# A change to a kernel

A Trainium2 kernel in raw Bass. Each change is traced through the code before it is run; then its result is given, and at the end why.

## The inputs

From the reference program:

~~~python
kernel_name = 'mk_cond_seq_d4_seqx_r8_38a781'
~~~

The reference program's inputs, by name, type and shape:

~~~text
x: float32 [32, 128, 144]
cond_1152: float32 [32, 144]
L0_cond_w_adaln: float32 [144, 864]
L0_cond_b_adaln: float32 [864]
L0_cond_w_qkv: float32 [144, 432]
L0_cond_b_qkv: float32 [432]
L0_cond_w_proj: float32 [144, 144]
L0_cond_b_proj: float32 [144]
L0_cond_w_gate: float32 [144, 4]
L0_cond_w1: float32 [4, 144, 576]
L0_cond_b1: float32 [4, 576]
L0_cond_w2: float32 [4, 576, 144]
L0_cond_b2: float32 [4, 144]
L1_cond_W_qkv: float32 [144, 432]
L1_cond_b_qkv: float32 [432]
L1_cond_W_proj: float32 [144, 144]
L1_cond_b_proj: float32 [144]
L1_cond_W_fc1: float32 [144, 576]
L1_cond_b_fc1: float32 [576]
L1_cond_W_fc2: float32 [576, 144]
L1_cond_b_fc2: float32 [144]
L1_cond_W_ada: float32 [144, 864]
L1_cond_b_ada: float32 [864]
L2_cond_g1: float32 [1]
L2_cond_g2: float32 [1]
L2_cond_qkv_w: float32 [432, 144]
L2_cond_qkv_b: float32 [432]
L2_cond_qg: float32 [1]
L2_cond_kg: float32 [1]
L2_cond_proj_w: float32 [144, 144]
L2_cond_proj_b: float32 [144]
L2_cond_fc1_w: float32 [576, 144]
L2_cond_fc1_b: float32 [576]
L2_cond_fc2_w: float32 [144, 576]
L2_cond_fc2_b: float32 [144]
L2_cond_ada_w: float32 [864, 144]
L2_cond_ada_b: float32 [864]
L3_cond_qkv_w: float32 [144, 432]
L3_cond_qkv_b: float32 [432]
L3_cond_proj_w: float32 [144, 144]
L3_cond_proj_b: float32 [144]
L3_cond_fc1_w: float32 [144, 576]
L3_cond_fc1_b: float32 [576]
L3_cond_fc2_w: float32 [576, 144]
L3_cond_fc2_b: float32 [144]
L3_cond_ada_w: float32 [144, 864]
L3_cond_ada_b: float32 [864]
~~~

## The kernel

This version passes the check below. Parts that the changes do not touch are left out, as marked.

~~~python
import math
from contextlib import ExitStack
import concourse.bass as bass
from concourse import mybir
F32 = mybir.dt.float32
F32R = mybir.dt.float32r
BF16 = mybir.dt.bfloat16
I32 = mybir.dt.int32
ALU = mybir.AluOpType
ACT = mybir.ActivationFunctionType
AX = mybir.AxisListType
B, T, C = 32, 128, 144
H, D = 16, 9
HID = 576
E = 4
L = 4
G = 4
NG = B // G
TG = G * T
CM = 128
CR_CH = C - CM
REM = 4 * CR_CH + 2
QK_ROWS = 96
QK_DIMS = QK_ROWS // H
# ... lines 25 to 36 stand in the diff
MAGIC = 0x5F3759DF
FC1_OF = [E * KT, KT, KT, KT]
Y_OF = [E * 2, 2, 2, 2]
SH1, SC1, SH2, SC2 = range(4)
def build(nc, io):
    ctx = ExitStack()
    with ctx:
        def sb(name, shape, dt=F32):
            return ctx.enter_context(nc.sbuf_tensor(name, shape, dt))
        def sem(name):
            return ctx.enter_context(nc.semaphore(name))
        X = sb("X", [T, B, C])
        ident = sb("ident", [128, 128])
        maskf = sb("maskf", [TB, 2, T])
        maskb = sb("maskb", [TB, 2, T], BF16)
# ... lines 52 to 54 left out
        g12 = sb("g12", [128, 2])
        mhalf = sb("mhalf", [128, G])
        si = sb("si", [128, B])
# ... lines 58 to 69 stand in the diff
        modr = sb("modr", [REM - 2, L, 4, B])
        gbuf = sb("gbuf", [T, 2, G, C])
        stat = sb("stat", [T, G, 6])
# ... lines 73 to 75 left out
        xr = sb("xr", [T, 2, G, 4, CR_CH])
        hT = sb("hT", [CM, 2, TG])
        hmod = sb("hmod", [REM - 2, TG])
        hhi = sb("hhi", [REM - 2, TG], F32R)
# ... lines 80 to 86 stand in the diff
        V = sb("V", [T, 2, G, VW])
        OT = sb("OT", [128, 2, 512])
        rec = sb("rec", [T, 2, H])
        On = sb("On", [T, G, C])
        Onr = sb("Onr", [T, G, 4, CR_CH])
        OnT = sb("OnT", [CM, TG])
        ohi = sb("ohi", [REM - 2, TG], F32R)
        onr = sb("onr", [REM, TG], F32R)
# ... lines 95 to 98 left out
        rank = sb("rank", [T, G, E])
        cmpb = sb("cmpb", [T, G, E])
        lmax = sb("lmax", [T, G])
        ebase = sb("ebase", [T, G, E])
        cw = sb("cw", [T, G, E])
        csum = sb("csum", [T, G])
        ss = sb("ss", [T, G, 2 * H])
        rs = sb("rs", [T, G, 2 * H])
        rt = sb("rt", [T, G, 2 * H])
# ... lines 108 to 117 stand in the diff
            .rearrange("p (a k n) -> p a k n", a=4, k=4)
        NST = 4
        stage = hid[:].rearrange("p k t -> p (k t)")[0:REM, 0:NST * HID].rearrange("p (s n) -> p s n", s=NST)
        bank = [ctx.enter_context(nc.psum_tensor(f"bank{i}", [128, 512], F32)) for i in range(8)]
        qk_scr = nc.dram_tensor("qk_scr", [2, 2, 3, D, H, TG], BF16, kind="Internal").ap()
        tok_scr = nc.dram_tensor("tok_scr", [2, 2, G, 3, D, H, T], BF16, kind="Internal").ap()
        v_scr = nc.dram_tensor("v_scr", [2, G, D, H, T], F32, kind="Internal").ap()
        gate_scr = nc.dram_tensor("gate_scr", [L, 2, B, C], F32, kind="Internal").ap()
        q_c, q_x0, q_x1, q_w0 = sem("q_c"), sem("q_x0"), sem("q_x1"), sem("q_w0")
# ... lines 127 to 132 stand in the diff
        q_vw, q_vr, q_mask = sem("q_vw"), sem("q_vr"), sem("q_mask")
        q_m = [sem("q_m0"), sem("q_m1")]
        q_g = [sem("q_g0"), sem("q_g1")]
        s_ada, s_ht, s_hr, s_qk, s_qt = sem("s_ada"), sem("s_ht"), sem("s_hr"), sem("s_qk"), sem("s_qt")
        s_v, s_sm, s_mt, s_st, s_pv = sem("s_v"), sem("s_sm"), sem("s_mt"), sem("s_st"), sem("s_pv")
        s_ot, s_otok, s_ont, s_onr, s_pj = sem("s_ot"), sem("s_otok"), sem("s_ont"), sem("s_onr"), sem("s_pj")
        s_fc1, s_y, s_lg, s_vt = sem("s_fc1"), sem("s_y"), sem("s_lg"), sem("s_vt")
        a_si, a_gt, a_ht, a_p1, a_qt = sem("a_si"), sem("a_gt"), sem("a_ht"), sem("a_p1"), sem("a_qt")
        a_sq, a_exp, a_v, a_ot, a_ont = sem("a_sq"), sem("a_exp"), sem("a_v"), sem("a_ot"), sem("a_ont")
        a_gelu, a_vt = sem("a_gelu"), sem("a_vt")
        d_set, d_wa, d_ws, d_mod, d_stat = sem("d_set"), sem("d_wa"), sem("d_ws"), sem("d_mod"), sem("d_stat")
        d_mv, d_xn, d_hm, a_ha, d_hr = sem("d_mv"), sem("d_xn"), sem("d_hm"), sem("a_ha"), sem("d_hr")
        d_r1, d_p2, d_sm, d_mt, d_rec = sem("d_r1"), sem("d_p2"), sem("d_sm"), sem("d_mt"), sem("d_rec")
        d_on, a_oa, d_onr, d_gate, d_ss = sem("d_on"), sem("a_oa"), sem("d_onr"), sem("d_gate"), sem("d_ss")
        d_nw, d_qn, d_top, d_cw, d_y = sem("d_nw"), sem("d_qn"), sem("d_top"), sem("d_cw"), sem("d_y")
        d_rep, d_xr, a_ox = sem("d_rep"), sem("d_xr"), sem("a_ox")
        g_zero, g_set, g_ra, g_rb, g_rc = sem("g_zero"), sem("g_set"), sem("g_ra"), sem("g_rb"), sem("g_rc")
# ... lines 150 to 167 stand in the diff
        def _(sp):
# ... lines 169 to 182 stand in the diff
            sp.dma_start(ident[:], io.ident).then_inc(q_c, 16)
            sp.dma_start(masks[:], io.masks).then_inc(q_c, 16)
            sp.dma_start(maskf[:], io.block_mask).then_inc(q_c, 16)
            for i, a in enumerate(io.gains):
                sp.dma_start(gains[:, i:i + 1], a.unsqueeze(0).to_broadcast([128, 1])).then_inc(q_c, 16)
            sp.dma_start(ada[:, 0, :], io.ada_w[0][0:CM, :]).then_inc(q_ada[0], 16)
            sp.dma_start(adar[0:CR_CH, 0, :], io.ada_w[0][CM:C, :]).then_inc(q_ada[0], 16)
            sp.dma_start(adar[CR_CH:CR_CH + 1, 0, :], io.ada_b[0].unsqueeze(0)).then_inc(q_ada[0], 16)
            xv = io.x.rearrange("b t c -> t b c")
            sp.dma_start(X[:, 0:2 * G, :], xv[:, 0:2 * G, :]).then_inc(q_x0, 16)
            sp.dma_start(wqkv[:, 0, :], io.qkv_w[0][0:CM, :]).then_inc(q_w0, 16)
            sp.dma_start(wproj[:, 0, :], io.proj_w[0][0:CM, :]).then_inc(q_w0, 16)
            for i in range(NEAR):
                load_chunk(i)
            for l in range(1, L):
                sp.dma_start(ada[:, l, :], io.ada_w[l][0:CM, :]).then_inc(q_ada[l], 16)
                sp.dma_start(adar[0:CR_CH, l, :], io.ada_w[l][CM:C, :]).then_inc(q_ada[l], 16)
                sp.dma_start(adar[CR_CH:CR_CH + 1, l, :], io.ada_b[l].unsqueeze(0)).then_inc(q_ada[l], 16)
# ... lines 201 to 205 left out
            for i in range(NEAR, NST + NEAR):
                load_chunk(i)
            def far_weights():
                for l in range(1, L):
# ... lines 210 to 222 stand in the diff
                             gate_scr[l, w, bass.ds(G * g, G), :].rearrange("b c -> (b c)").unsqueeze(0)
                             .to_broadcast([T, G * C])).then_inc(q_g[p], 16)
            def write_parts(l, n, p):
                for m in range(3):
# ... lines 227 to 229 left out
                    for side in range(2):
                        a = max(0, QK_DIMS * m - D * side)
# ... lines 232 to 234 left out
                        r0 = H * (a + D * side) - QK_ROWS * m
                        src = parts[r0:r0 + H * (b - a), m]
                        if l < 3:
                            sp.dma_start(qk_scr[p, side, :, a:b].rearrange("a d h t -> (d h) a t"), src).then_inc(q_w, 16)
                            continue
                        for part in range(3):
                            sp.dma_start(tok_scr[p, side, :, part, a:b].rearrange("b d h t -> (d h) b t"),
                                         src[:, part].rearrange("r (b t) -> r b t", b=G)).then_inc(q_w, 16)
                if l == 3:
# ... lines 244 to 250 stand in the diff
                for s in range(2):
                    r0 = 64 * s
                    for part in range(3):
                        rows = (3 - part) * D
# ... lines 255 to 272 stand in the diff
                if l == 3:
                    sp.wait_ge(s_v, CR + 2 * n)
# ... lines 275 to 302 stand in the diff
                write_parts(l, n0, 0)
# ... lines 304 to 327 stand in the diff
                n1 = 16 * l + 8
                load_gates(l, 1, 0, 0, n1)
                def step(g, p):
                    if l == L - 1:
                        sp.wait_ge(g_x, CR + 2 * (n1 + g + 1))
                        sp.dma_start(io.out.rearrange("b t c -> t b c")[:, bass.ds(G * g, G), :],
                                     X[:, bass.ds(G * g, G), :]).then_inc(q_out, 16)
                with sp.Fori(0, 3) as i:
                    load_gates(l, 1, 2 * i + 1, 1, n1 + 2 * i + 1)
                    step(2 * i, 0)
                    load_gates(l, 1, 2 * i + 2, 0, n1 + 2 * i + 2)
                    step(2 * i + 1, 1)
                load_gates(l, 1, 7, 1, n1 + 7)
                step(6, 0)
                step(7, 1)
            far_weights()
# ... lines 344 to 350 stand in the diff
        @block.tensor
        def _(pe):
            for x in (s_ada, s_ht, s_hr, s_qk, s_qt, s_v, s_sm, s_mt, s_st, s_pv, s_ot, s_otok, s_ont, s_onr,
                      s_pj, s_fc1, s_y, s_lg, s_vt):
                pe.sem_inc(x, CR)
            def layer_mods(l):
# ... lines 357 to 369 left out
                for k, col in enumerate((2 * C, 5 * C)):
                    pe.matmul(bank[o + 2][0:B, C * k:C * k + C], si[:], ada[:, l, col:col + C], start=True, stop=False)
                    mm = pe.matmul(bank[o + 2][0:B, C * k:C * k + C], sir[:], adar[:, l, col:col + C],
                                   start=False, stop=True)
                mm.then_inc(s_ada, 1)
            def t_main(n1, p, o):
                pe.wait_ge(d_xn, CR + 4 * (n1 + 1))
                for b in range(G):
                    mm = pe.transpose(bank[o][:, T * b:T * b + T], xn[:, p, b, 0:CM], ident[:])
# ... lines 379 to 396 left out
            def q_and_k(l, n, n1, p, where):
                if l == 2:
                    pe.wait_ge(a_qt, CR + 4 * (n - 16 + 1))
                    pe.wait_ge(d_qn, CR + 8 * (n - 16 + 1))
                    for m, o in where:
                        if o == 2:
                            pe.wait_ge(d_r1, CR + 3 * n + m)
                        for b in range(G):
                            mm = pe.transpose(bank[o][0:QK_ROWS, T * b:T * b + T],
# ... lines 406 to 422 left out
            def values(l, p, q):
                if l == 3:
                    for i in range(H // 2):
                        mm = pe.transpose(bank[3 + q][:, G * D * i:G * D * i + G * D],
                                          vT[:, H // 2 * q + i:H * T:H], ident[0:G * D, 0:G * D])
                    mm.then_inc(s_v, 1)
                    return
                for b in (2 * q, 2 * q + 1):
                    out = bank[3 + q][:, C * (b % 2):C * (b % 2) + C]
# ... lines 432 to 449 stand in the diff
                pe.wait_ge(d_mt, CR + u)
                pe.transpose(bank[7][:].bitcast(BF16)[0:H, 0:T], negm[:, up, :], identb[:]).then_inc(s_mt, 1)
# ... lines 452 to 459 stand in the diff
                if c % 2 == 0:
                    pe.wait_ge(a_ot, CR + 2 * nb - 1 + c // 2)
# ... lines 462 to 466 left out
                for i in range(4):
                    h = 4 * c + i
                    mm = pe.matmul(bank[6 - c // 2][32 * i:32 * i + 32, T * (c % 2):T * (c % 2) + T], V[:, p, b, VS * h:VS * h + 32],
                                   prob[:, c, T * i:T * i + T], start=True, stop=True)
                mm.then_inc(s_pv, 1)
            def to_tokens(nb, par):
                pe.wait_ge(a_ot, CR + 2 * (nb + 1))
                pe.wait_ge(d_on, CR + nb)
                for c in range(4):
                    mm = pe.transpose(bank[7][:, T * c:T * c + T], OT[:, par, T * c:T * c + T], ident[:])
                mm.then_inc(s_otok, 1)
            def turn_back(n):
                pe.wait_ge(d_on, CR + 4 * (n + 1))
                for b in range(G):
                    mm = pe.transpose(bank[7][:, T * b:T * b + T], On[:, b, 0:CM], ident[:])
                mm.then_inc(s_ont, 1)
                pe.wait_ge(a_ox, CR + n + 1)
                pe.sem_inc(alone, 1)
                for b in range(G):
                    mm = pe.transpose(bank[6][0:REM - 2, T * b:T * b + T],
# ... lines 487 to 505 left out
            def attention(l):
# ... lines 507 to 554 left out
                pe.wait_ge(q_m[0], 16 * (2 * n0 + 1))
                for c in range(2):
                    scores(l, 16 * n0 + c, 0, 0, c)
                def step(g, p, f1, nxt):
                    n, n1 = n0 + g, m0 + g
                    weigh.n, weigh.gates = n, 2 * n1
                    pair = g // 2 if isinstance(g, int) else step.i
                    for j in range(G):
                        nb = 4 * n + j
                        for c in range(4):
                            K = 4 * nb + c
                            if c < 2 or j < G - 1 or nxt:
                                if c == 2:
                                    pe.wait_ge(q_m[(j + 1) % 2], 16 * (2 * n + (j + 1) // 2 + 1))
# ... lines 569 to 571 left out
                            weigh(K, nb, j, p, c)
                            if c == 2 and l < 3 and (j < 2 or nxt):
                                if j == 0:
                                    pe.wait_ge(d_gate, CR + 2 * n1)
# ... lines 576 to 583 stand in the diff
                            elif nxt:
                                scores_for_max(l, 4 * n + ahead, ahead - G, 1 - p, cm)
                            if j == 0 and c == 3 and f1:
# ... lines 587 to 595 left out
                            if c == 3 and j > 0:
                                if l < 3 and (j < 2 or nxt):
                                    pe.wait_ge(d_mt, CR + nb + 3)
# ... lines 599 to 604 left out
                    if nxt:
                        pe.wait_ge(d_sm, CR + 4 * (4 * n + 6) + 2)
# ... lines 607 to 612 left out
                    if nxt and l == 3:
                        if f1:
                            pe.wait_ge(a_vt, CR + 2 * (n - 24 + 3))
# ... lines 616 to 631 left out
                step(6, 0, False, True)
                step(7, 1, False, False)
            def mlp(l):
# ... lines 635 to 641 stand in the diff
                pe.wait_ge(d_onr, CR + n_last)
                def first(e, f0):
                    for m in range(KT):
                        rows = min(128, HID - 128 * m)
                        cols = slice(128 * m, 128 * m + rows)
                        k = fc1_slot(l, e)
                        out = bank[2 + m % 3][0:rows, :]
# ... lines 649 to 655 left out
                def second(e, f0, y0, n1):
                    k = fc1_slot(l, e)
                    for q in range(2):
# ... lines 659 to 662 left out
                        for b in (2 * q, 2 * q + 1):
                            out = bank[5 + q][:, C * (b % 2):C * (b % 2) + C]
                            for t in range(KT):
                                if q == 0 and b == 0:
                                    pe.wait_ge(a_gelu, CR + f0 + t + 1)
                                rows = 128 if t < KT - 1 else TAIL + 1
                                mm = pe.matmul(out, hid[0:rows, t, T * b:T * b + T], wfc2[0:rows, k, t, :],
# ... lines 670 to 707 left out
        def _(act):
# ... lines 709 to 711 left out
            def mod_main(l, which, g, p, n1, o):
                act.wait_ge(s_ht, CR + n1 + 1)
                for b in range(G):
                    at = bass.ds(G * g + b, 1)
# ... lines 716 to 718 left out
            def round_rem(n1):
                act.wait_ge(d_hm, CR + 4 * (n1 + 1))
                act.wait_ge(d_hr, CR + n1)
                act.activation(hhi[:], hmod[:], ACT.Copy).then_inc(a_ha, 1)
            def part1(l, n, q_reuse, tiles=range(3), bank_of=lambda m: m):
                for m in tiles:
# ... lines 725 to 727 left out
                    act.activation(parts[:, m, 0, :], bank[bank_of(m)][0:QK_ROWS, :], ACT.Copy).then_inc(a_p1, 1)
            def values_t_out(n, q_reuse):
                for m, rows in enumerate(TOK_V):
# ... lines 731 to 737 stand in the diff
                    act.wait_ge(s_qt, CR + r + 1)
                    act.wait_ge(d_ss, CR + r - 1)
                    act.activation(sq[:, b % 2, :], bank[o][:, 0:2 * C], ACT.Square).then_inc(a_sq, 1)
                    act.activation(qs[:, b, :], bank[o][:, 0:2 * C], ACT.Copy).then_inc(a_qt, 1)
            def values_out(l, n, p, q):
                act.wait_ge(s_v, CR + 2 * n + q + 1)
                if l == 3:
                    out = V[:, p, :, VS * H // 2 * q:VS * H // 2 * (q + 1)].rearrange("t b (h e) -> t b h e", e=VS)
                    act.activation(out[:, :, :, 0:D], bank[3 + q][:, 0:2 * C].rearrange("t (h b d) -> t b h d", b=G, d=D),
                                   ACT.Copy).then_inc(a_v, 1)
# ... lines 748 to 751 left out
            def attention(l):
# ... lines 753 to 765 left out
                def weighed_out(nb, par, half):
                    act.wait_ge(s_pv, CR + 4 * nb + 2 * half + 2)
# ... lines 768 to 773 stand in the diff
                    act.activation(prob[:, c, :], bank[c % 2][:], ACT.Exp, scale=scale).then_inc(a_exp, 1)
                for c in range(2):
                    weights(16 * n0 + c, c)
                def step(g, p, f1, nxt):
                    n, n1 = n0 + g, m0 + g
                    for j in range(G):
                        nb = 4 * n + j
                        for c in range(4):
                            if c < 2 or j < G - 1 or nxt:
                                weights(4 * nb + c + 2, (c + 2) % 4)
                            if c == 2:
# ... lines 785 to 790 stand in the diff
                                mod_main(l, 0, g + 2, p, n1 + 2, 2)
                            if f1 and l != 2 and (j, c) in ((2, 1), (3, 0)):
# ... lines 793 to 798 left out
                    if nxt and l < 3:
# ... lines 800 to 807 left out
                    act.activation(OnT[:], bank[7][:], ACT.Copy).then_inc(a_ont, 1)
                    act.wait_ge(s_onr, CR + n + 1)
                    act.wait_ge(d_onr, CR + n)
                    act.activation(ohi[:], bank[6][0:REM - 2, :], ACT.Copy).then_inc(a_oa, 1)
# ... lines 812 to 823 left out
            def mlp(l):
                m0 = 16 * l + 8
                func = ACT.Gelu if l == 3 else ACT.Gelu_apprx_tanh
# ... lines 827 to 833 stand in the diff
                        y0 = y_base[l] + Y_OF[l] * g + 2 * e
                        for m in range(KT):
                            rows = min(128, HID - 128 * m)
                            act.wait_ge(s_fc1, CR + f0 + m + 1)
                            if m == 0:
                                act.wait_ge(s_y, CR + y0)
                            act.activation(hid[0:rows, m, :], bank[2 + m % 3][0:rows, :], func) \
                                .then_inc(a_gelu, 1)
                        if e == 0 and nxt:
                            mod_main(l, 1, g + 1, 1 - p, m0 + g + 1, 0)
                            round_rem(m0 + g + 1)
                with act.Fori(0, 3) as i:
                    step(2 * i, 0, True)
                    step(2 * i + 1, 1, True)
                step(6, 0, True)
                step(7, 1, False)
            act.wait_ge(q_c, 16 * 9)
            act.activation(si[:], si[:], ACT.Silu).then_inc(a_si, 1)
            act.activation(sir[0:CR_CH], sir[0:CR_CH], ACT.Silu).then_inc(a_si, 1)
            for l in range(L):
                act.wait_ge(s_ada, CR + l + 1)
# ... lines 855 to 858 left out
            for l in range(L):
                attention(l)
                mlp(l)
        @block.vector
        def _(dve):
            for x in (d_set, d_wa, d_ws, d_mod, d_stat, d_mv, d_xn, d_hm, d_hr, d_r1, d_p2, d_sm, d_mt, d_rec,
                      d_on, d_onr, d_gate, d_ss, d_nw, d_qn, d_top, d_cw, d_y, d_rep, d_xr):
                dve.sem_inc(x, CR)
            def split_chunk(i):
# ... lines 868 to 877 stand in the diff
                                         ALU.mult, ALU.add).then_inc(d_ws, 1)
            def stats(l, which, g, p, n1):
# ... lines 880 to 1143 left out
            def replicate(l):
                dve.wait_ge(q_ada[l], 48)
                dve.wait_ge(s_ada, CR + l - 1)
                for a, src in ((0, ada[:, l, :]), (1, adar[:, l, :])):
                    rows = src.shape[0]
                    src = src.rearrange("p (w s c) -> p w s c", w=2, s=3)
                    for w in range(2):
                        out = ada4[0:rows, 2 * (l % 2) + a, 2 * w:2 * w + 2, :].rearrange("p s (r c) -> p s r c", r=4)
                        ins = dve.tensor_copy(out, src[:, w, 0:2, CM:C].unsqueeze(2).to_broadcast([rows, 2, 4, CR_CH]))
                ins.then_inc(d_rep, 1)
            def take_mods(l):
                o = 3 * (l % 2)
                dve.wait_ge(s_ada, CR + l + 1)
                for out, src in ((modm[:, l], bank[o][:, 0:4 * B]), (modr[:, l], bank[o + 1][0:REM - 2, 0:4 * B])):
                    out = out.rearrange("c (w s) b -> c w s b", s=2)
                    src = src.rearrange("c (w s b) -> c w s b", s=2, b=B)
                    dve.tensor_copy(out[:, :, 0, :], src[:, :, 0, :])
                    ins = dve.tensor_scalar(out[:, :, 1, :], src[:, :, 1, :], 1.0, None, ALU.add)
                ins.then_inc(d_mod, 1)
            dve.memset(sir[:], 1.0).then_inc(d_set, 1)
            dve.memset(mhalf[:], -0.5)
            dve.memset(hr[REM - 2:REM].bitcast(F32), 1.0)
            dve.memset(onr[REM - 2:REM].bitcast(F32), 1.0)
# ... lines 1167 to 1169 left out
            dve.tensor_scalar(g12[:], gains[:, 0:2], float(C) ** 0.5, None, ALU.mult).then_inc(d_set, 1)
            replicate(0)
            for i in range(NEAR):
                split_chunk(i)
            for l in range(L):
# ... lines 1175 to 1193 stand in the diff
            for x in (g_zero, g_set, g_ra, g_rb, g_rc, g_rd, g_rs, g_p3, g_x, g_ew):
                pool.sem_inc(x, CR)
# ... lines 1196 to 1250 left out
            def mlp(l):
                m0 = 16 * l + 8
                def step(g, p, nxt):
                    if nxt:
                        norm_factor(l, 1, 1 - p, m0 + g + 1)
                    if l == 0:
                        pool.wait_ge(d_top, CR + 2 * g + 2)
                        pool.tensor_tensor(cw[:], ebase[:], lg[:], ALU.pow).then_inc(g_ew, 1)
                    add_to_x(g, m0 + g)
                norm_factor(l, 1, 0, m0)
                with pool.Fori(0, 3) as i:
                    step(2 * i, 0, True)
                    step(2 * i + 1, 1, True)
                step(6, 0, True)
                step(7, 1, False)
            pool.memset(V[:], 0.0).then_inc(g_zero, 1)
            pool.memset(ebase[:], math.e)
# ... lines 1268 to 1273 stand in the diff
                mlp(l)
class Inputs:
    pass
def kernel(**inputs):
# ... lines 1278 to 1282 left out
    def put(name, a):
        a = np.ascontiguousarray(a)
        arrays["in_" + name] = a
        return nc.dram_tensor("in_" + name, list(a.shape), F32, kind="ExternalInput").ap()
# ... lines 1287 to 1289 left out
    io = Inputs()
    io.x = given("x")
    io.cT = given("cond_1152", turned=True)
    io.ident = put("ident", np.eye(128, dtype=np.float32))
# ... lines 1294 to 1296 left out
    io.masks = put("masks", masks)
    own = np.arange(T)[None, :] // H == np.arange(TB)[:, None]
    io.block_mask = put("block_mask", np.stack([np.where(own, 0.0, MASK), own], axis=1).astype(np.float32))
    io.gains = [given("L2_cond_" + x) for x in ("g1", "g2", "qg", "kg")]
    ada = [("L0_cond_w_adaln", "L0_cond_b_adaln"), ("L1_cond_W_ada", "L1_cond_b_ada"),
           ("L2_cond_ada_w", "L2_cond_ada_b"), ("L3_cond_ada_w", "L3_cond_ada_b")]
    qkv = [("L0_cond_w_qkv", "L0_cond_b_qkv"), ("L1_cond_W_qkv", "L1_cond_b_qkv"),
           ("L2_cond_qkv_w", "L2_cond_qkv_b"), ("L3_cond_qkv_w", "L3_cond_qkv_b")]
    proj = [("L0_cond_w_proj", "L0_cond_b_proj"), ("L1_cond_W_proj", "L1_cond_b_proj"),
            ("L2_cond_proj_w", "L2_cond_proj_b"), ("L3_cond_proj_w", "L3_cond_proj_b")]
    fc1 = [("L1_cond_W_fc1", "L1_cond_b_fc1"), ("L2_cond_fc1_w", "L2_cond_fc1_b"), ("L3_cond_fc1_w", "L3_cond_fc1_b")]
# ... lines 1308 to 1321 left out
    ada, qkv, proj = pairs(ada, 2), qkv_pairs(qkv), pairs(proj, 2)
    fc1, fc2 = pairs(fc1, 1), pairs(fc2, 1)
    w1, b1, w2, b2 = (given("L0_cond_" + x) for x in ("w1", "b1", "w2", "b2"))
# ... lines 1325 to 1327 left out
    io.ada_w, io.ada_b = [w for w, _ in ada], [b for _, b in ada]
    io.qkv_w, io.proj_w = [w for w, _ in qkv], [w for w, _ in proj]
    io.gate_w = given("L0_cond_w_gate")
# ... lines 1331 to 1335 left out
    io.rest = rest
    io.mlp = lambda k: (fc1[k][0], fc2[k][0], fc2[k][1])
    io.out = nc.dram_tensor("out", [B, T, C], F32, kind="ExternalOutput").ap()
# ... lines 1339 to 1341 left out
~~~

## The check

Each version is built for the chip and then run in the instruction-level simulator with its race detector on. The run must end, and the outputs must be finite and agree with the reference within bounds. A version can fail by a data race, a semaphore race, a deadlock, NaN or inf, wrong values, a read of memory that it has not written, or a refusal by the build. The simulator fills memory that was never written with NaN and refuses most reads of bytes that still belong to an earlier tile. The race detector takes semaphore waits and drains, with what follows from them, as order. Queue order serves between TensorE's matmuls and transposes, except in the row-tile case below; on another engine it does not order a compute instruction's write after an earlier compute instruction's read, whatever the distance. It also counts as data races, when nothing orders them, two engines on one PSUM bank and 32-partition quadrant, reads included; two matmuls from different row tiles of one tiling mode into one bank and quadrant; and two Pool instructions in which different Q7 cores both read or both write the same 16 partitions, the cores being counted from each operand's start partition. A wait on an engine's compute instruction covers its earlier compute instructions. Most reads of SBUF or PSUM bytes last written under another tensor's name are refused, padding included.

## Change 1, to the kernel above

~~~diff
--- before.py
+++ after.py
@@ -25,12 +25,12 @@
 KS = 6 * D
 TB = T // H
 TOK_V = [96, 48]
-TOK_KS = KS + TB
 MASK = -1e30
 KT = HID // 128 + 1
 TAIL = HID - 128 * (KT - 1)
 VS = D + 1
 VW = H * VS + 32
+BF16_ONES = 1.0 + 0x3F80 / 2 ** 23
 CR = 64
 LN_EPS = 1e-6
 RMS_EPS2 = 1e-24
@@ -58,12 +58,12 @@
         sir = sb("sir", [CR_CH + 1, B])
         wqkv = sb("wqkv", [CM, L, 3 * C])
         wproj = sb("wproj", [CM, L, C])
-        wfc1 = sb("wfc1", [CM, L + E - 1, HID])
-        wfc2 = sb("wfc2", [128, L + E - 1, KT, C])
+        wfc1 = sb("wfc1", [CM, E, HID])
+        wfc2 = sb("wfc2", [128, E, KT, C])
         wgate = sb("wgate", [CM, E])
         rqkv = sb("rqkv", [REM, L, 3 * C], F32R)
         rproj = sb("rproj", [REM, L, C], F32R)
-        rfc1 = sb("rfc1", [REM, L + E - 1, HID], F32R)
+        rfc1 = sb("rfc1", [REM, E, HID], F32R)
         rgate = sb("rgate", [REM - 2, E], F32R)
         wtmp = sb("wtmp", [REM, HID], F32R)
         modm = sb("modm", [CM, L, 4, B])
@@ -80,7 +80,8 @@
         hr = sb("hr", [REM, 2, TG], F32R)
         parts = sb("parts", [QK_ROWS, 3, 3, TG], BF16)
         res = sb("res", [QK_ROWS, 2, TG])
-        qk = sb("qk", [128, 2, 2, 8, TG], BF16)
+        qq = sb("qq", [128, 2, 2, 8, TG], BF16)
+        kk = sb("kk", [128, 2, 8, TG], BF16)
         negm = sb("negm", [T, 2, H], BF16)
         mT = sb("mT", [H, 2, T], BF16)
         prob = sb("prob", [T, 4, 512])
@@ -108,10 +109,10 @@
         hid_f = hid[:].rearrange("p k t -> p (k t)")
         qs = hid_f[:, 0:G * 2 * C].rearrange("t (b n) -> t b n", b=G)
         sq = hid_f[:, G * 2 * C:(G + 2) * 2 * C].rearrange("t (b n) -> t b n", b=2)
-        vt = wfc1[0:TOK_V[0], L - 1:L + 1, 0:TG]
+        vt = [wfc1[0:TOK_V[0], E - 1, 0:TG], wfc2[0:TOK_V[1], E - 1].rearrange("p k c -> p (k c)")[:, 0:TG]]
         vT = hid_f[0:G * D, 0:H * T]
         gsb = parts[0:B].rearrange("p m a t -> p (m a t)").bitcast(F32)[:, 0:L * 2 * C].rearrange("b (l n) -> b l n", l=L)
-        qk_f = qk[:].rearrange("p a b h t -> p (a b h t)").bitcast(F32)
+        qk_f = qq[:].rearrange("p a b h t -> p (a b h t)").bitcast(F32)
         ada = qk_f[:, 0:L * 6 * C].rearrange("p (l n) -> p l n", l=L)
         adar = qk_f[0:CR_CH + 1, L * 6 * C:2 * L * 6 * C].rearrange("p (l n) -> p l n", l=L)
         ada4 = qk_f[:, 2 * L * 6 * C:2 * L * 6 * C + 2 * 2 * 4 * 4 * CR_CH] \
@@ -127,6 +128,7 @@
         q_ada = [sem(f"q_ada{l}") for l in range(L)]
         q_w1 = sem("q_w1")
         q_st = [sem(f"q_st{i}") for i in range(NST)]
+        q_late, q_w2 = [sem(f"q_late{i}") for i in range(L - 1)], sem("q_w2")
         q_gs, q_out = sem("q_gs"), sem("q_out")
         q_w = sem("q_w")
         q_r = [[sem(f"q_r{p}{s}") for s in range(2)] for p in range(2)]
@@ -150,18 +152,24 @@
         g_rd, g_rs, g_p3, g_x, g_ew = sem("g_rd"), sem("g_rs"), sem("g_p3"), sem("g_x"), sem("g_ew")
         alone = sem("alone")
         block = ctx.enter_context(nc.Block())
-        chunks = [("qkv", l) for l in range(1)] + [("proj", 0), ("gate", 0)] + [("fc1", L - 1 + e) for e in range(E)]
+        chunks = [("qkv", 0), ("proj", 0), ("gate", 0)] + [("fc1", L - 1 + e) for e in range(E)]
         for l in range(1, L):
-            chunks += [("qkv", l), ("proj", l), ("fc1", l - 1)]
+            chunks += [("qkv", l), ("proj", l)]
         NEAR = 2
+        EARLY = len(chunks)
+        chunks += [("fc1", l - 1) for l in range(1, L)]
         WIDTH = {"qkv": 3 * C, "proj": C, "fc1": HID, "gate": E}
         SPLIT = {"qkv": rqkv, "proj": rproj, "fc1": rfc1}
+        def slot(what, k):
+            return k - (L - 1) if what == "fc1" and k >= L - 1 else k
+        def staged(i):
+            return i % NST if i < EARLY else i - EARLY
         def written(l, n):
             return 64 * (n + 1) if l < 3 else 64 * 24 + 192 * (n + 1 - 24)
         def read(l, pair):
             return 96 * (4 * l + pair + 1) if l < 3 else 96 * 12 + 144 * (pair + 1)
         def fc1_slot(l, e):
-            return L - 1 + e if l == 0 else l - 1
+            return e if l == 0 else l - 1
         fc1_base = [8 * sum(FC1_OF[:l]) for l in range(L + 1)]
         y_base = [8 * sum(Y_OF[:l]) for l in range(L + 1)]
         @block.sync
@@ -169,14 +177,15 @@
             def load_chunk(i):
                 what, k = chunks[i]
                 n = WIDTH[what]
-                if i >= NST:
+                done = q_st[i % NST] if i < EARLY else q_late[i - EARLY]
+                if NST <= i < EARLY:
                     sp.wait_ge(d_ws, CR + i - NST + 1)
                 src, bias = io.rest(what, k)
-                sp.dma_start(stage[0:4 * CR_CH, i % NST, 0:n], src.unsqueeze(0).to_broadcast([4, CR_CH, n])) \
-                    .then_inc(q_st[i % NST], 16)
+                sp.dma_start(stage[0:4 * CR_CH, staged(i), 0:n], src.unsqueeze(0).to_broadcast([4, CR_CH, n])) \
+                    .then_inc(done, 16)
                 if bias is not None:
-                    sp.dma_start(stage[4 * CR_CH:REM, i % NST, 0:n], bias.unsqueeze(0).to_broadcast([2, n])) \
-                        .then_inc(q_st[i % NST], 16)
+                    sp.dma_start(stage[4 * CR_CH:REM, staged(i), 0:n], bias.unsqueeze(0).to_broadcast([2, n])) \
+                        .then_inc(done, 16)
             sp.dma_start(si[:], io.cT[0:CM]).then_inc(q_c, 16)
             sp.wait_ge(d_set, CR + 1)
             sp.dma_start(sir[0:CR_CH], io.cT[CM:C]).then_inc(q_c, 16)
@@ -210,13 +219,22 @@
                     sp.dma_start(wqkv[:, l, :], io.qkv_w[l][0:CM, :]).then_inc(q_w1, 16)
                     sp.dma_start(wproj[:, l, :], io.proj_w[l][0:CM, :]).then_inc(q_w1, 16)
                 sp.dma_start(wgate[:], io.gate_w[0:CM, :]).then_inc(q_w1, 16)
-                for k in range(L + E - 1):
-                    w1, w2, b2 = io.mlp(k)
-                    sp.dma_start(wfc1[:, k, :], w1[0:CM, :]).then_inc(q_w1, 16)
-                    sp.dma_start(wfc2[:, k, 0:KT - 1, :], w2[0:128 * (KT - 1), :].rearrange("(k p) c -> p k c", p=128)) \
-                        .then_inc(q_w1, 16)
-                    sp.dma_start(wfc2[0:TAIL, k, KT - 1, :], w2[128 * (KT - 1):HID, :]).then_inc(q_w1, 16)
-                    sp.dma_start(wfc2[TAIL:TAIL + 1, k, KT - 1, :], b2.unsqueeze(0)).then_inc(q_w1, 16)
+                for e in range(E):
+                    load_mlp(L - 1 + e, q_w1)
+            def load_mlp(k, done):
+                w1, w2, b2 = io.mlp(k)
+                at = slot("fc1", k)
+                sp.dma_start(wfc1[:, at, :], w1[0:CM, :]).then_inc(done, 16)
+                sp.dma_start(wfc2[:, at, 0:KT - 1, :], w2[0:128 * (KT - 1), :].rearrange("(k p) c -> p k c", p=128)) \
+                    .then_inc(done, 16)
+                sp.dma_start(wfc2[0:TAIL, at, KT - 1, :], w2[128 * (KT - 1):HID, :]).then_inc(done, 16)
+                sp.dma_start(wfc2[TAIL:TAIL + 1, at, KT - 1, :], b2.unsqueeze(0)).then_inc(done, 16)
+            def late_weights():
+                sp.wait_ge(s_y, CR + y_base[1])
+                for i in range(EARLY, len(chunks)):
+                    load_chunk(i)
+                for l in range(1, L):
+                    load_mlp(l - 1, q_w2)
             def load_gates(l, w, g, p, n1):
                 sp.wait_ge(d_gate, CR + 2 * n1 - 2)
                 sp.dma_start(gbuf[:, p, :, :].rearrange("t b c -> t (b c)"),
@@ -244,7 +262,7 @@
                     for m in range(2):
                         sp.wait_ge(a_vt, CR + 2 * (n - 24) + m + 1)
                         sp.dma_start(v_scr[p, :, 6 * m:6 * m + TOK_V[m] // H].rearrange("b d h t -> (d h) b t"),
-                                     vt[0:TOK_V[m], m, :].rearrange("r (b t) -> r b t", b=G)).then_inc(q_vw, 16)
+                                     vt[m].rearrange("r (b t) -> r b t", b=G)).then_inc(q_vw, 16)
             def read_parts(l, n, p):
                 sp.wait_ge(s_st, CR + 16 * (n - 1))
                 sp.wait_ge(q_w, written(l, n))
@@ -255,18 +273,19 @@
                         if l < 3:
                             q_src, k_src = (qk_scr[p, side, :, :, 8 * s:8 * s + 8].rearrange("a d h t -> (a d) (h t)")
                                             for side in range(2))
-                            dst = qk[r0:r0 + rows, p].rearrange("r s h t -> r s (h t)")
-                            sp.dma_start(dst[:, 0], q_src[0:rows]).then_inc(q_r[p][s], 16)
-                            sp.dma_start(dst[:, 1], k_src[D * part:D * part + D].unsqueeze(0)
+                            q_dst = qq[r0:r0 + rows, p, s].rearrange("r h t -> r (h t)")
+                            k_dst = kk[r0:r0 + rows, p].rearrange("r h t -> r (h t)")
+                            sp.dma_start(q_dst, q_src[0:rows]).then_inc(q_r[p][s], 16)
+                            sp.dma_start(k_dst, k_src[D * part:D * part + D].unsqueeze(0)
                                          .to_broadcast([3 - part, D, 8 * TG])).then_inc(q_r[p][s], 16)
                         else:
                             bs = slice(2 * s, 2 * s + 2)
-                            dst = qk[r0:r0 + rows, p].rearrange("r s h t -> r s (h t)") \
-                                .rearrange("r s (b x) -> r s b x", b=2)
-                            sp.dma_start(dst[:, 0], tok_scr[p, 0].rearrange("b a d h t -> (a d) b (h t)")[0:rows, bs]) \
+                            q_dst = qq[r0:r0 + rows, p, s].rearrange("r h t -> r (h t)").rearrange("r (b x) -> r b x", b=2)
+                            k_dst = kk[r0:r0 + rows, p].rearrange("r h t -> r (h t)").rearrange("r (b x) -> r b x", b=2)
+                            sp.dma_start(q_dst, tok_scr[p, 0].rearrange("b a d h t -> (a d) b (h t)")[0:rows, bs]) \
                                 .then_inc(q_r[p][s], 16)
                             for i in range(3 - part):
-                                sp.dma_start(dst[D * i:D * i + D, 1],
+                                sp.dma_start(k_dst[D * i:D * i + D],
                                              tok_scr[p, 1, :, part].rearrange("b d h t -> d b (h t)")[:, bs]) \
                                     .then_inc(q_r[p][s], 16)
                         r0 += rows
@@ -275,28 +294,21 @@
                     sp.sem_inc(alone, 1)
                     sp.wait_ge(q_vw, 32 * (n + 1 - 24))
                     sp.dma_start(vT, v_scr[p].rearrange("b d h t -> (b d) (h t)")).then_inc(q_vr, 16)
-            def write_max(l, u, up, b, p):
-                if l < 3:
-                    sp.wait_ge(d_mt, CR + u + 1)
-                    sp.dma_start(qk[KS:KS + 65:64, p, 0, :, T * b:T * b + T], mT[:, up, :]).then_inc(q_m[up], 16)
-                else:
-                    sp.wait_ge(d_sm, CR + 4 * (u + 1))
-                    r = 64 * (b // 2) + TOK_KS
-                    row = qk[r:r + 1, p, 0].rearrange("r h t -> r (h t)")[:, H * T * (b % 2):H * T * (b % 2) + H * T]
-                    sp.dma_start(row.rearrange("r (m t) -> r m t", t=H), negm[:, up, :]).then_inc(q_m[up], 16)
             def attention(l):
                 n0, n1 = 8 * l, 16 * l
                 if l == 0:
                     sp.wait_ge(q_gs, 16 * L)
                     sp.wait_ge(s_ada, CR + L)
                     sp.wait_ge(d_set, CR + 3)
+                    sp.wait_ge(g_set, CR + 4)
                 load_gates(l, 0, 0, 0, n1)
                 if l == 3:
                     sp.wait_ge(s_st, CR + 16 * n0)
                     for p in range(2):
-                        for side in range(2):
-                            for r in (KS, 64 + KS):
-                                sp.dma_start(qk[r:r + TB, p, side].rearrange("r h t -> r (h t)")
+                        for half in range(2):
+                            for side, dst in enumerate((qq[:, p, half], kk[:, p])):
+                                r = 64 * half + KS
+                                sp.dma_start(dst[r:r + TB].rearrange("r h t -> r (h t)")
                                              .rearrange("r (x t) -> r x t", t=T),
                                              maskb[:, side, :].unsqueeze(1).to_broadcast([TB, 2 * H, T])) \
                                     .then_inc(q_mask, 16)
@@ -304,24 +316,18 @@
                 read_parts(l, n0, 0)
                 write_parts(l, n0 + 1, 1)
                 read_parts(l, n0 + 1, 1)
-                write_max(l, 4 * n0, 0, 0, 0)
-                write_max(l, 4 * n0 + 1, 1, 1, 0)
                 def step(g, p, f1, nxt):
                     n = n0 + g
                     if nxt:
                         load_gates(l, 0, g + 1, 1 - p, n1 + g + 1)
-                    for j in range(G):
-                        u = 4 * n + j + 2
-                        if j < 2:
-                            write_max(l, u, j % 2, j + 2, p)
-                        elif nxt:
-                            write_max(l, u, j % 2, j - 2, 1 - p)
                     if f1:
                         write_parts(l, n + 2, p)
                         read_parts(l, n + 2, p)
                 with sp.Fori(0, 3) as i:
                     step(2 * i, 0, True, True)
                     step(2 * i + 1, 1, True, True)
+                if l == 1:
+                    late_weights()
                 step(6, 0, False, True)
                 step(7, 1, False, False)
             def mlp(l):
@@ -344,7 +350,7 @@
             for l in range(L):
                 attention(l)
                 if l == 0:
-                    for i in range(NST + NEAR, len(chunks)):
+                    for i in range(NST + NEAR, EARLY):
                         load_chunk(i)
                 mlp(l)
             sp.wait_ge(q_out, 16 * NG)
@@ -432,18 +438,19 @@
                     pe.matmul(out, hT[:, p, T * b:T * b + T], wqkv[:, l, 2 * C:3 * C], start=True, stop=False)
                     mm = pe.matmul(out, hr[:, p, T * b:T * b + T], rqkv[:, l, 2 * C:3 * C], start=False, stop=True)
                 mm.then_inc(s_v, 1)
-            def operand(l, side, p, b, h, with_max):
+            def operand(l, side, p, b, h, rows):
+                s = h // 8 if l < 3 else b // 2
+                tile = qq[0:rows, p, s] if side == 0 else kk[0:rows, p]
                 if l < 3:
-                    s = h // 8
-                    return qk[64 * s:64 * s + KS + with_max, p, side, h % 8, T * b:T * b + T]
-                s, at = b // 2, H * T * (b % 2)
-                return qk[64 * s:64 * s + TOK_KS + with_max, p, side].rearrange("r h t -> r (h t)")[:, at + h:at + H * T:H]
+                    return tile[:, h % 8, T * b:T * b + T]
+                at = H * T * (b % 2)
+                return tile.rearrange("r h t -> r (h t)")[:, at + h:at + H * T:H]
             def scores_for_max(l, u, b, p, c):
                 pe.wait_ge(d_sm, CR + 4 * u + c - 1)
                 for i in range(4):
                     h = 4 * c + i
-                    mm = pe.matmul(bank[3 + c % 2][:, T * i:T * i + T], operand(l, 0, p, b, h, 0),
-                                   operand(l, 1, p, b, h, 0), start=True, stop=True)
+                    mm = pe.matmul(bank[3 + c % 2][:, T * i:T * i + T], operand(l, 0, p, b, h, 127),
+                                   operand(l, 1, p, b, h, 127), start=True, stop=True)
                 mm.then_inc(s_sm, 1)
             def turn_max(u, up):
                 pe.wait_ge(d_sm, CR + 4 * (u + 1))
@@ -452,8 +459,8 @@
             def scores(l, K, b, p, c):
                 for i in range(4):
                     h = 4 * c + i
-                    mm = pe.matmul(bank[c % 2][:, T * i:T * i + T], operand(l, 1, p, b, h, 1),
-                                   operand(l, 0, p, b, h, 1), start=True, stop=True)
+                    mm = pe.matmul(bank[c % 2][:, T * i:T * i + T], operand(l, 1, p, b, h, 128),
+                                   operand(l, 0, p, b, h, 128), start=True, stop=True)
                 mm.then_inc(s_st, 1)
             def weigh(K, nb, b, p, c):
                 pe.wait_ge(a_exp, CR + K + 1)
@@ -576,8 +583,9 @@
                                 elif j > 1:
                                     pe.wait_ge(d_on, CR + nb - 1)
                                 turn_max(nb + 2, j % 2)
-                            if nxt and (j, c) in ((1, 2), (2, 0)):
-                                pe.wait_ge(q_r[1 - p][c == 0], read(l, pair + p))
+                            if nxt and (j, c) == (1, 2):
+                                for half in range(2):
+                                    pe.wait_ge(q_r[1 - p][half], read(l, pair + p))
                             ahead, cm = (j + 2, c + 2) if c < 2 else (j + 3, c - 2)
                             if ahead < G:
                                 scores_for_max(l, 4 * n + ahead, ahead, p, cm)
@@ -635,7 +643,10 @@
                 m0 = 16 * l + 8
                 n_last = 8 * (l + 1)
                 if l == 0:
-                    pe.wait_ge(q_w1, 16 * (2 * (L - 1) + 1 + 4 * (L + E - 1)))
+                    pe.wait_ge(q_w1, 16 * (2 * (L - 1) + 1 + 4 * E))
+                    pe.wait_ge(d_ws, CR + EARLY + 1)
+                if l == 1:
+                    pe.wait_ge(q_w2, 16 * 4 * (L - 1))
                     pe.wait_ge(d_ws, CR + len(chunks) + 1)
                 pe.wait_ge(a_exp, CR + 16 * n_last)
                 pe.wait_ge(d_gate, CR + 2 * m0)
@@ -731,7 +742,7 @@
                     act.wait_ge(s_vt, CR + 2 * (n - 24) + m + 1)
                     if m == 0 and q_reuse:
                         act.wait_ge(q_vw, 32 * (n - 24))
-                    act.activation(vt[0:rows, m, :], bank[3 + m][0:rows, :], ACT.Copy).then_inc(a_vt, 1)
+                    act.activation(vt[m], bank[3 + m][0:rows, :], ACT.Copy).then_inc(a_vt, 1)
             def head_squares(n, where):
                 for b, o in where:
                     r = 4 * (n - 16) + b
@@ -768,6 +779,18 @@
                     act.wait_ge(s_otok, CR + nb - 1)
                     cols = slice(2 * T * half, 2 * T * half + 2 * T)
                     act.activation(OT[:, par, cols], bank[6 - half][:, 0:2 * T], ACT.Copy).then_inc(a_ot, 1)
+                def write_max(u, up, b, p):
+                    row = qq[127:128, p].rearrange("r s h t -> r (s h) t")
+                    if l < 3:
+                        act.wait_ge(d_mt, CR + u + 1)
+                        act.dma_start(row[:, :, T * b:T * b + T], mT[:, up, :]).then_inc(q_m[up], 16)
+                    else:
+                        act.wait_ge(d_sm, CR + 4 * (u + 1))
+                        row = row.rearrange("r h t -> r (h t)")[:, H * T * b:H * T * b + H * T]
+                        act.dma_start(row.rearrange("r (m t) -> r m t", t=H), negm[:, up, :]).then_inc(q_m[up], 16)
+                act.wait_ge(s_st, CR + 16 * n0)
+                write_max(4 * n0, 0, 0, 0)
+                write_max(4 * n0 + 1, 1, 1, 0)
                 def weights(K, c):
                     act.wait_ge(s_st, CR + K + 1)
                     act.wait_ge(s_pv, CR + K - 3)
@@ -785,6 +808,8 @@
                                 weighed_out(nb, j % 2, 0)
                             if j > 0 and c == 0:
                                 weighed_out(nb - 1, (j - 1) % 2, 1)
+                            if c == 3 and (j < 2 or nxt):
+                                write_max(nb + 2, j % 2, (j + 2) % G, p if j < 2 else 1 - p)
                             if j == 1 and c == 0 and f1:
                                 round_rem(n1 + 2)
                             if j == 1 and c == 2 and f1:
@@ -827,7 +852,7 @@
                 mod_main(l, 1, 0, 0, m0, 0)
                 round_rem(m0)
                 if l == 0:
-                    act.wait_ge(d_ws, CR + len(chunks) + 1)
+                    act.wait_ge(d_ws, CR + EARLY + 1)
                 def step(g, p, nxt):
                     for e in range(E if l == 0 else 1):
                         f0 = fc1_base[l] + FC1_OF[l] * g + KT * e
@@ -868,10 +893,14 @@
                 what, k = chunks[i]
                 n = WIDTH[what]
                 rows = REM - 2 if what == "gate" else REM
-                dve.wait_ge(q_st[i % NST], sum((16 if chunks[x][0] == "gate" else 32) for x in range(i % NST, i + 1, NST)))
-                st = stage[0:rows, i % NST, 0:n]
-                out = rgate[:] if what == "gate" else SPLIT[what][:, k, :]
-                dve.wait_ge(d_ws, CR + i)
+                if i < EARLY:
+                    dve.wait_ge(q_st[i % NST],
+                                sum((16 if chunks[x][0] == "gate" else 32) for x in range(i % NST, i + 1, NST)))
+                else:
+                    dve.wait_ge(q_late[i - EARLY], 32)
+                st = stage[0:rows, staged(i), 0:n]
+                out = rgate[:] if what == "gate" else SPLIT[what][:, slot(what, k), :]
+                dve.wait_ge(d_ws, CR + (i if i < EARLY else i + 1))
                 dve.tensor_copy(wtmp[0:rows, 0:n], st).then_inc(d_wa, 1)
                 dve.wait_ge(d_wa, CR + i + 1)
                 dve.scalar_tensor_tensor(out, wtmp[0:rows, 0:n].bitcast(F32), masks[0:rows, 1:2], st,
@@ -1175,19 +1204,20 @@
                 if l + 1 < L:
                     replicate(l + 1)
                 take_mods(l)
-            for r0 in (32, 96):
-                ins = dve.memset(qk[r0:r0 + 32, :, 1, :, :], 1.0)
-            ins.then_inc(d_set, 1)
+            dve.memset(qq[:, 0].rearrange("p s h t -> p (s h t)").bitcast(F32), 0.0).then_inc(d_set, 1)
             dve.wait_ge(d_mod, CR + L)
             dve.wait_ge(q_x0, 16)
             attention(0)
-            for i in range(NEAR, len(chunks)):
+            for i in range(NEAR, EARLY):
                 split_chunk(i)
-            dve.wait_ge(d_ws, CR + len(chunks))
+            dve.wait_ge(d_ws, CR + EARLY)
             dve.memset(hid[TAIL:TAIL + 1, KT - 1, :], 1.0).then_inc(d_ws, 1)
             mlp(0)
             for l in range(1, L):
                 attention(l)
+                if l == 1:
+                    for i in range(EARLY, len(chunks)):
+                        split_chunk(i)
                 mlp(l)
         @block.gpsimd
         def _(pool):
@@ -1268,6 +1298,12 @@
             pool.wait_ge(g_zero, CR + 1)
             ones = V[:].rearrange("t p b v -> t (p b) v")[:, :, 0:H * VS].rearrange("t a (h e) -> t a h e", e=VS)
             pool.memset(ones[:, :, :, D], 1.0).then_inc(g_set, 1)
+            for i, r0 in enumerate((32, 96)):
+                pool.wait_ge(g_set, CR + i + 1)
+                pool.memset(kk[r0:r0 + 32].rearrange("p a h t -> p (a h t)").bitcast(F32), BF16_ONES).then_inc(g_set, 1)
+            pool.wait_ge(g_set, CR + 3)
+            pool.wait_ge(s_ada, CR + L)
+            pool.memset(qq[:, 1].rearrange("p s h t -> p (s h t)").bitcast(F32), 0.0).then_inc(g_set, 1)
             pool.wait_ge(d_set, CR + 2)
             for l in range(L):
                 attention(l)
~~~

### Trace

**Step 1. The diff, hunk by hunk.**
- Constants: `TOK_KS` goes, `BF16_ONES` comes.
- `wfc1`, `wfc2` and `rfc1` shrink from 7 slots to 4.
- `qk` becomes `qq` [128, p, half, 8, TG] and `kk` [128, p, 8, TG].
- `vt` becomes two views; `qk_f` is now a view of `qq`.
- New semaphores `q_late` and `q_w2`; chunks are split at `EARLY`; `slot` and `staged` appear, and `fc1_slot` changes.
- SP: `load_chunk`, `load_mlp`, `late_weights`, `read_parts` and the mask DMAs change. `write_max` leaves SP, and a wait on `g_set` is added.
- PE: operands take 127 or 128 rows; the `q_r` waits merge at (1,2); the weight waits in `mlp` change.
- ACT: `vt[m]`, the new `write_max` DMAs and the wait at `EARLY + 1` change.
- DVE: late splits and the memset of `qq[:, 0]`. Pool: memsets of `kk` and of `qq[:, 1]`.

**Step 2. Space.** `kk` adds 2·8·512·2 = 16384 bytes per partition. The three missing slots save 6912 + 8640 + 6912 = 22464 bytes. The total falls by 6080, so space is no concern.

**Step 3. Is the widened contraction right?** For head h, s = h//8. `qq[0:128, p, s]` holds q in rows 64s to 64s+53, and `kk[0:128, p]` holds both halves' keys. The other half's rows meet q rows that must be zero. `read_parts` writes only `qq[r0:r0 + rows, p, s]` with r0 from 64s, so those zeros survive. In `kk`, rows 54–63 and 118–126 are ones against zeros of q. Row 127 is one against the negated max. `scores_for_max` stops at row 127 exclusive, so an old max does not enter. In layer 3 the masks take rows 54–61 and 118–125 of the matching half only, still eight DMAs on `q_mask`. Values agree.

**Step 4. Constant.** 1.0 is 0x3F800000; adding 0x3F80/2^23 gives 0x3F803F80, two bf16 ones in one word. Exact.

**Step 5. The initial memsets against the aliases.** `qk_f` has 8192 fp32 columns: `ada` 0–3455, `adar` to 6911, `ada4` to 7935. `qq[:, 0]` is columns 0–4095 and `qq[:, 1]` the rest. Can the DVE memset overtake reads of `ada`? `take_mods(3)` waits `s_ada` at CR+4, after PE's last matmul over it. DVE's own earlier `replicate(3)` reads are ordered only if PE waited on `d_rep` for layer 3; that wait lies in left-out lines, but PE has to have it to read `ada4`. Pool waits `s_ada, CR + L` before touching `qq[:, 1]`, with the same chain.

**Step 6. Pool cores.** `kk[32:64]` and `kk[96:128]` run on cores counted from those starts, unlike the 128-partition memsets. The waits on `g_set` at CR+1, CR+2 and CR+3 separate each neighbour. The fourth increment brings CR+4, which SP awaits along with `d_set, CR + 3` before its first `read_parts` DMA into `qq` or `kk`.

**Step 7. Are all `kk` rows written before PE reads them?** Rows 0–53 and 64–117 come from DMAs (27+18+9 rows per half), and ones cover the rest. A half-0 score now reads half-1 rows too. In the steady state both `q_r[1 - p][half]` are awaited at (1,2), just before `scores_for_max` of the next group's unit 0 with cm 0. SP issues both halves behind the same `q_w` wait, so waiting earlier for half 1 adds no new dependence. For the first group of a layer the waits sit in the left-out PE lines; whether both precede the first c = 0 is not printed.

**Step 8. Reuse of `qq` and `kk`.** `read_parts(n + 2)` waits `s_st` at CR + 16(n+1), which is every score of group n. PE matmuls complete in order, so the max scores are covered.

**Step 9. `write_max` on ACT: addressing.** For l < 3 the destination is [1,16,128] at (s h), source `mT` [16,128]; head 8s+h' lands at s, h'. For layer 3, offset 2048·b equals 4096·(b//2) + 2048·(b%2), the offset `operand` uses. Last case b = 3: 6144 to 8191, inside the row.

**Step 10. `write_max`: order and counts.** ACT at (j, 3) of unit nb sends unit nb+2 on parity j%2. PE at (j, 2) waits for unit nb+1 with 16·(2n + (j+1)//2 + 1). For n = 0, j = 0 that is `q_m[1]` at 16, the prologue's second DMA. For j = 1 it is `q_m[0]` at 32, sent at (0,3). For j = 3 it is `q_m[0]` at 48, sent at (2,3) for the next group. Could two DMAs of one parity fill each other's count? Unit nb+2's `d_mt` needs `turn_max` at (nb, 2), after PE observed unit nb's count at (nb−1, 2). In layer 3 its `d_sm` needs scores issued after that same wait. The row's old readers, unit u−8, finished on PE before that too. At a layer switch `act.wait_ge(s_st, CR + 16 * n0)` covers the different layout.

**Step 11. Can ACT block the ring?** At (nb, 3) ACT has issued `weights` up to 4nb+5 and both halves of the output copies that PE needs through `turn_max` at (nb, 2). `weigh` at c = 2 wants `a_ot` at 2nb, supplied at (nb, 0) or at the group's end. `turn_max(nb + 2)` wants maxima scored at (nb, 0) and (nb, 1). For j > 0 PE itself stops at c = 3 for the same `d_mt`. DVE's exact order is left out, but no printed line makes `d_mt` need later ACT work.

**Step 12. Late chunks.** There are 7 + 6 = 13 early chunks and 3 late ones. `s_y` reaches CR+64 at the end of `mlp(0)`, so `late_weights` in attention 1 does not stall. Late stages use `hid` columns 0–1727. The row of ones sits in columns 2048–2559 and is untouched. `qs`, `sq` and `vT` belong to layers 2 and 3.

**Step 13. Their counters.** `d_ws` is CR+13 after the early splits and CR+14 after the ones. Late i = 13 waits CR+14, i = 15 waits CR+16, and the end is CR+17 = `len(chunks) + 1`, what PE awaits in `mlp(1)`. `d_wa` at CR+i+1 has no extra increment. `q_late` gets 32 each and `q_w2` gets 12·16 = 192. `q_w1` gets 16·(7+16), as PE waits. ACT's writes to `hid` in `mlp(1)` follow `s_fc1`, hence follow the splits. Layer l uses slot l−1, overwritten after `s_y` covers the experts' reads.

**Step 14. `vt`.** `vt[0]` is slot 3 of `wfc1` (96 rows) and `vt[1]` slot 3 of `wfc2` (48 rows, 512 of 720 columns). Late loads fill slots 0–2, and slot 3 was last read in layer 0.

**Step 15. Weighing.** No printed line shows a fault. The riskiest new access is PE's read of all `kk` rows across halves, closed in steady state by the paired `q_r` waits at (1,2); its prologue counterpart is unseen. The next risk is ACT's blocking wait on `d_mt`. The forecast is a pass, with a data race at a layer's first scores as the main alternative.

Verdict before the run: it passes the check (chance of passing: 77 in 100).

### Result

The version passed the check.

## Why change 1 passed

A near version failed with a data race:

~~~text
RaceCondition: Serialization hazard (Pool instruction with Q7 core 2 writing SBUF partitions 32-47 then Pool instruction with Q7 core 0 writing SBUF partitions 32-47): the earlier instruction is Pool instruction #7 and engine Pool is only synchronized with Pool instructions through #5 when the current instruction issues; two Q7 cores both reading, or both writing, the same 16 SBUF partitions at the same time can corrupt data and hang the Pool engine (seen on trn2 hardware). Make the Pool engine wait for the earlier instruction's completion before it issues the current one.
Earlier instruction:
[cut]
~~~

From that version to this one:

~~~diff
--- before.py
+++ after.py
@@ -301,5 +301,5 @@
                     sp.wait_ge(s_ada, CR + L)
                     sp.wait_ge(d_set, CR + 3)
-                    sp.wait_ge(g_set, CR + 3)
+                    sp.wait_ge(g_set, CR + 4)
                 load_gates(l, 0, 0, 0, n1)
                 if l == 3:
@@ -1299,7 +1299,8 @@
             ones = V[:].rearrange("t p b v -> t (p b) v")[:, :, 0:H * VS].rearrange("t a (h e) -> t a h e", e=VS)
             pool.memset(ones[:, :, :, D], 1.0).then_inc(g_set, 1)
-            for r0 in (32, 96):
-                ins = pool.memset(kk[r0:r0 + 32].rearrange("p a h t -> p (a h t)").bitcast(F32), BF16_ONES)
-            ins.then_inc(g_set, 1)
+            for i, r0 in enumerate((32, 96)):
+                pool.wait_ge(g_set, CR + i + 1)
+                pool.memset(kk[r0:r0 + 32].rearrange("p a h t -> p (a h t)").bitcast(F32), BF16_ONES).then_inc(g_set, 1)
+            pool.wait_ge(g_set, CR + 3)
             pool.wait_ge(s_ada, CR + L)
             pool.memset(qq[:, 1].rearrange("p s h t -> p (s h t)").bitcast(F32), 0.0).then_inc(g_set, 1)
~~~

The place most easily broken is the new run of Pool memsets. `pool.memset(ones[:, :, :, D], 1.0)` starts at partition 0, so core 2 writes partitions 32-47. `kk[32:64]` starts at 32, so core 0 writes those same partitions. By the message, two Q7 cores writing the same 16 partitions need the earlier instruction's completion awaited. `pool.wait_ge(g_set, CR + i + 1)` does this: at i = 0 it demands CR+1, which the ones memset supplies.

The near version had no such wait before the `kk` memsets, and its message names core 2, then core 0, on 32-47. The pair is likely the ones memset and `kk[32:64]`, since the message gives only instruction #7.

The second `kk` memset puts cores 0 and 1 on 96-127, where the 128-partition memset used cores 6 and 7. That one is already complete by then. `pool.wait_ge(g_set, CR + 3)` holds `qq[:, 1]`, which again starts at 0, behind both `kk` memsets. Each memset now increments, so the total is four and SP's `pool`-side gate becomes `sp.wait_ge(g_set, CR + 4)`. With the old CR+3, SP could go on before the `qq[:, 1]` zeros (not run).

On a chip. No chip run of this version is shown, and a pass in the simulator leaves that open.

The trace in hindsight. Step 6 closed the risk that the near run exposes: it counted cores from each operand's start and matched CR+1, CR+2, CR+3 and SP's CR+4. 

Recounted and holding: the 6080 bytes saved, 13 early and 3 late chunks, `d_ws` ending at CR+17, `q_w2` at 192, and the `q_m` values 16, 32 and 48.

Step 15 ranked the cross-half `kk` read highest and did not name the Pool memsets among the leading risks.

Step 5 inferred PE's `d_rep` wait from left-out lines, step 7 left the first-group `q_r` waits open, and step 11 lacked DVE's order. The pass settles all three for the checker.

To carry over. When Pool memsets of partition slices are added beside full-height ones, count the Q7 cores from each operand's start and check for a completion wait wherever different cores meet on the same 16 partitions. If increments are added for those waits, recount every wait on that semaphore on other engines.
